# A change to a kernel

A Trainium2 kernel in raw Bass. Each change is traced through the code before it is run; then its result is given, and at the end why.

## The inputs

The reference program's inputs, by name, type and shape:

~~~text
x: float32 [8, 96, 56, 56]
L0_conv_ln1_w: float32 [96]
L0_conv_ln1_b: float32 [96]
L0_conv_w_nnmf: float32 [96, 24, 3, 3]
L0_conv_ln2_w: float32 [96]
L0_conv_ln2_b: float32 [96]
L0_conv_w1: float32 [96, 384]
L0_conv_b1: float32 [384]
L0_conv_w2: float32 [384, 96]
L0_conv_b2: float32 [96]
~~~

## The kernel

This version passes the check below. Parts that the changes do not touch are left out, as marked.

~~~python
import numpy as np
import concourse.bass as bass
from concourse import mybir
from contextlib import ExitStack
N_IMG, C, H, W = 8, 96, 56, 56
GROUPS = 4
CG = C // GROUPS
HID = 384
N_ITER = 25
EPS = 1e-12
LN1_EPS = 1e-6
LN2_EPS = 1e-5
Q = 32
SLOTS = H // 4
WP = W + 2
R_SLOTS = SLOTS + 1
BANK = 512
PLANE, R_PLANE = SLOTS * W, R_SLOTS * W
SPLIT = 7
WP16 = W + 4
H_SCALE, W_SCALE = 2.0 ** 15, 2.0 ** 15
R_SCALE = H_SCALE * W_SCALE
BATCH = 2
N_BATCH = N_IMG // BATCH
PLANES = BATCH * GROUPS
PAIRS = 3
SPARE = -1
ORDER = [("C", 0, 0), ("C", 0, 1), ("T", 1, 0), ("C", 0, 2), ("T", 1, 1), ("C", 0, 3), ("T", 1, 2), ("S", 0, 0),
# ... lines 29 to 31 left out
LAST_ORDER = [step for step in ORDER if step[:2] != ("T", 0)]
# ... lines 33 to 39 left out
def build_nnmf_block(nc, x, ln1_w, ln1_b, w_nnmf, ln2_w, ln2_b, w1, b1, w2, b2, out):
# ... lines 41 to 44 left out
    y_dram = nc.dram_tensor("y_scratch", (N_IMG, C, H, W), f32, kind="Internal").ap()
    n_dram = nc.dram_tensor("n_scratch", (N_IMG, C, H, W), f32, kind="Internal").ap()
# ... lines 47 to 49 left out
    h_first = H_SCALE / C
    h_first_hi = float(np.float16(h_first))
    h_first_lo = float(np.float16(h_first - h_first_hi))
    x_q, y_q, n_q = row_quads(x), row_quads(y_dram), row_quads(n_dram)
    with ExitStack() as ctx:
        def sb(name, shape, dt=f32):
            return ctx.enter_context(nc.sbuf_tensor(name, shape, dt))
        def sem(name):
            return ctx.enter_context(nc.semaphore(name))
        xn = sb("xn", [128, BATCH, GROUPS, R_PLANE])
# ... lines 60 to 63 left out
        r_even = sb("r_even", [128, BATCH, GROUPS, R_SLOTS, WP])
        r_odd = sb("r_odd", [128, BATCH, GROUPS, SLOTS, WP])
        seed = sb("seed", [128, 2, R_PLANE])
        xseed = sb("xseed", [128, 2, R_PLANE])
        usum = sb("usum", [128, BATCH, PLANE])
        norm = sb("norm", [128, BATCH, R_PLANE])
# ... lines 70 to 72 left out
        ln_par = sb("ln_par", [128, 4, GROUPS])
# ... lines 74 to 78 left out
        G_R, G_H, G_X, G_LN1, G_LN2 = range(5)
        guard = sb("guard", [128, len(GUARDS)])
        ps = ctx.enter_context(nc.psum_tensor("ps", [128, 8 * BANK], f32))
# ... lines 82 to 89 left out
        MT_ROWS = 8
        MT = MT_ROWS * W
        xn_flat = xn[:, :, :, :].rearrange("p a g c -> p (a g c)")
        HT = HID // 128
        def carve(start, parts, count):
            return xn_flat[0:parts, start:start + count * MT].rearrange("p (n c) -> p n c", n=count)
        m_n, m_y = carve(0, C, 2), carve(2 * MT, C, 2)
        m_hid, m_out = carve(4 * MT, 128, 2 * HT), carve((4 + 2 * HT) * MT, C, 2)
        def rows(ap):
            return ap.rearrange("p (s w) -> p s w", w=W)
        def unit_slots(unit, slots):
            pair = PAIRS if unit == SPARE else unit % PAIRS
            start = 2 * BANK * pair + BANK - W * (slots - SPLIT)
            return rows(ps[:, start:start + W * slots])
# ... lines 104 to 109 left out
        buffers_cleared = sem("buffers_cleared")
        weight_step = sem("weight_step")
        weights_ready = sem("weights_ready")
        xn_in = sem("xn_in")
# ... lines 114 to 120 stand in the diff
        scaled = sem("scaled")
        affine_done = sem("affine_done")
        x_scaled = sem("x_scaled")
        x_ready = sem("x_ready")
# ... lines 125 to 129 left out
        norm_seed_ready = sem("norm_seed_ready")
        norm_step = sem("norm_step")
        xseed_ready = sem("xseed_ready")
        prod_done = sem("prod_done")
# ... lines 134 to 139 stand in the diff
        u_ready = sem("u_ready")
        part_done = sem("part_done")
        usum_ready = sem("usum_ready")
        h_ready = sem("h_ready")
        h_both = sem("h_both")
        y_ready = sem("y_ready")
        mlp_n_in = [sem("mlp_n_in0"), sem("mlp_n_in1")]
        mlp_y_in = [sem("mlp_y_in0"), sem("mlp_y_in1")]
        hidden_done = sem("hidden_done")
        gelu_done = sem("gelu_done")
        mlp_done = sem("mlp_done")
        out_ready = sem("out_ready")
        out_stored = sem("out_stored")
        block = ctx.enter_context(nc.Block())
        PLANES_PB = N_ITER * PLANES
        HI_PB = PLANES_PB - GROUPS
        H_PB = PLANES_PB + GROUPS
# ... lines 157 to 164 stand in the diff
        NS_PB = HEAD_LOGS + N_ITER * BATCH + BATCH
        LN_STEPS, INV_STEPS = 3, 2
        HEAD_STEPS = BATCH * (LN_STEPS + INV_STEPS)
        STEPS_PB = HEAD_STEPS + N_ITER * BATCH * INV_STEPS + BATCH * LN_STEPS
        WEIGHT_STEPS = 8
        N_PARAM_DMA = 4 * 4 + 4
        LOAD = 16 * 4 * PLANES
# ... lines 172 to 178 stand in the diff
            if n < GROUPS + 2:
                return rows(x_res[:, n - GROUPS, :]), 1
            return r_odd[:, 1, n - GROUPS - 2, :, 1:1 + W], 2
        RESIDUAL_PLANES = (GROUPS, 2, 2)
        def t_rank(image, g):
            return plane_index(image, g) + (PLANES if image == 0 else 0)
        def iterations(eng, body):
# ... lines 186 to 188 left out
        def batches(eng, body):
            with eng.Fori(0, N_BATCH - 1) as b:
                body(b, False)
            body(N_BATCH - 1, True)
        MLP_PAIRS, MLP_TILES = N_IMG // 2, H // MT_ROWS
        def mlp_loop(eng, body):
            with eng.Fori(0, MLP_PAIRS) as m:
                with eng.Fori(0, MLP_TILES) as t:
# ... lines 197 to 202 stand in the diff
            sp.sem_inc(n_stored, PRIMED_DMA)
            sp.wait_ge(w_cleared, 1)
            for g in range(GROUPS):
                sp.dma_start(w_raw[Q * g:Q * g + CG, :],
                             w_nnmf[CG * g:CG * (g + 1)].rearrange("o i a b -> o (i a b)")).then_inc(w_in, 16)
            def load_x(b):
                for image in range(BATCH):
                    for g in range(GROUPS):
                        for j in range(4):
                            q = (j + 1) % 4
                            first = 1 if q == 0 else 0
# ... lines 214 to 233 left out
            def batch(b, last):
                load_residual(b, GROUPS)
                load_residual(b, GROUPS + 1)
                for n in range(GROUPS):
                    sp.wait_ge(conv_done, b * PLANES_PB + ((N_ITER - 1) * PLANES + n + 1))
                    load_residual(b, n)
                for n in range(2):
                    sp.wait_ge(conv_done, b * PLANES_PB + ((N_ITER - 1) * PLANES + GROUPS + n + 1))
                    load_residual(b, GROUPS + 2 + n)
                if not last:
                    sp.wait_ge(ratio_ready, (b + 1) * PLANES_PB)
                    load_x(b + 1)
                for n in range(PLANES):
                    image, g = divmod(n, GROUPS)
                    sp.wait_ge(y_ready, b * PLANES + n + 1)
# ... lines 249 to 272 stand in the diff
            pool.memset(xn[:, :, :, :], 0.0)
            pool.memset(x_res[:, :, :], 0.0).then_inc(buffers_cleared, 1)
            pool.memset(wt_t[:, :, :, :, :, :], 0.0)
            pool.memset(wt_c[:, :, :, :, :], 0.0)
            pool.memset(ln_par[:, :, :], 0.0).then_inc(buffers_cleared, 1)
            for n, eps in enumerate(GUARDS):
                pool.memset(guard[:, n:n + 1], eps)
            pool.memset(h_even[:, :, :, :, :, :].bitcast(f32), 0.0)
            pool.memset(h_odd[:, :, :, :, :, :].bitcast(f32), 0.0).then_inc(buffers_cleared, 1)
            def first_h():
# ... lines 283 to 285 left out
                pool.memset(h_odd[:, 0, :, 1, 1:SLOTS, 2:2 + W], h_first_lo).then_inc(h_set, 1)
            pool.wait_ge(buffers_cleared, 3)
            first_h()
            def xseed_plane(rank, image, g, first=False):
                pool.wait_ge(seed_ready, rank + 1)
                if not first:
                    pool.wait_ge(ratio_ready, rank - 1)
# ... lines 293 to 301 stand in the diff
                        if what == "T":
                            xseed_plane(planes + t_rank(image, g), image, g)
                        elif what == "C" and g == 1:
                            pool.wait_ge(u_ready, planes + (plane_index(image, g) + 1))
                            pool.tensor_tensor(usum[:, image, :], h[:, image, 0, :], h[:, image, 1, :], ALU.add)\
                                .then_inc(part_done, 1)
                        elif what == "C" and g == 2:
                            parts = b * 2 * US_PB + it * (2 * BATCH) + 2 * image
                            pool.wait_ge(u_ready, planes + (plane_index(image, g) + 1))
                            pool.wait_ge(part_done, parts + 1)
                            pool.tensor_tensor(usum[:, image, :], usum[:, image, :], h[:, image, 2, :], ALU.add)\
                                .then_inc(part_done, 1)
                iterations(pool, iteration)
                if not last:
                    first_h()
            batches(pool, batch)
        @block.tensor
# ... lines 319 to 326 stand in the diff
                earlier = 0 if pos >= PAIRS else 1
                what, image, g = order[pos - PAIRS] if pos >= PAIRS else ORDER[pos - PAIRS]
                if what == "T":
                    pe.wait_ge(ratio_ready, planes + (t_rank(image, g) + 1 - earlier * PLANES))
                elif what == "C":
                    pe.wait_ge(u_ready, planes + (plane_index(image, g) + 1))
                else:
                    pe.wait_ge(norm_step, b * STEPS_PB + it * (BATCH * INV_STEPS)
# ... lines 335 to 338 left out
            def ones_sum(unit, slots, srcs, after_each=None, before_each=None):
                for n, src in enumerate(srcs):
                    if before_each:
                        before_each(n)
                    for half in range(2):
                        dst, a, e = bank_part(unit, slots, half)
                        last = pe.matmul(dst, negones[:, :], src[:, a:e, :], start=n == 0, stop=n == len(srcs) - 1,
                                         skip_group_check=True)
                    if after_each:
                        last.then_inc(after_each, 1)
                return last
            def transposed_conv(unit, image, g):
                for half in range(2):
                    dst, a, e = bank_part(unit, R_SLOTS, half)
                    for kx in range(3):
                        col = 1 + 2 - kx
                        for part, (w_part, h_part) in enumerate(((0, 0), (1, 0), (0, 1))):
                            for tile, src in ((0, h_odd), (64, h_even)):
                                last = pe.matmul(dst[tile:tile + 64], wt_t[:, w_part, g, kx, :, :]
# ... lines 358 to 361 left out
                return last
            def conv(unit, image, g):
                for half in range(2):
                    dst, a, e = bank_part(unit, SLOTS, half)
                    for kx in range(3):
                        for tile, src in ((0, r_even), (64, r_odd)):
                            last = pe.matmul(dst[tile:tile + 64], wt_c[:, g, kx, :, :].rearrange("p a b -> p (a b)"),
# ... lines 369 to 391 stand in the diff
                    elif g == 3:
                        pe.wait_ge(ratio_ready, b * PLANES_PB + 1)
                    pe.wait_ge(h_both, b * PLANES_PB + (g + 1))
                    transposed_conv(HEAD_UNITS + g, 0, g).then_inc(recon_done, 1)
# ... lines 396 to 401 stand in the diff
                            pe.wait_ge(h_both, planes + (t_rank(image, g) + 1))
                            transposed_conv(unit, image, g).then_inc(recon_done, 1)
                        elif what == "C":
                            pe.wait_ge(ratio_both, planes + (plane_index(image, g) + 1))
                            conv(unit, image, g).then_inc(conv_done, 1)
                        else:
# ... lines 408 to 417 stand in the diff
                for e in range(2):
                    pe.wait_ge(mlp_n_in[e], 16 * k + 16)
                    for c in range(HT):
                        last = pe.matmul(ps[:, BANK * (HT * e + c):BANK * (HT * e + c) + MT], w1_sb[:, 128 * c:128 * (c + 1)], m_n[:, e, :],
                                         start=True, stop=True)
                    last.then_inc(hidden_done, 1)
                pe.wait_ge(out_ready, PRIMED + 2 * k)
                for e in range(2):
                    pe.wait_ge(gelu_done, 2 * k + (e + 1))
                    for c in range(HT):
                        last = pe.matmul(ps[0:C, BANK * (2 * HT + e):BANK * (2 * HT + e) + MT], w2_sb[:, c, :], m_hid[:, HT * e + c, :],
                                         start=c == 0, stop=c == HT - 1)
                    last.then_inc(mlp_done, 1)
            mlp_loop(pe, tiles)
        @block.scalar
        def _(act):
# ... lines 434 to 436 left out
            act.wait_ge(buffers_cleared, 3)
            for ky in range(3):
                for row in range(2):
                    for g in range(GROUPS):
                        def spread(dst, src, q):
                            return act.activation(
                                dst[Q * q:Q * (q + 1), g, :, row, :],
                                src[Q * g:Q * (g + 1), 3 * Q * ky:3 * Q * (ky + 1)]
                                .rearrange("p (k m) -> p k m", m=Q), ACT.Copy)
                        spread(wt_t[:, 0], w_hi, 1 + row + 1 - ky)
                        spread(wt_t[:, 1], w_lo, 1 + row + 1 - ky)
# ... lines 448 to 453 stand in the diff
                act.activation(dst, dst, ACT.Exp, scale=power).then_inc(signal, 1)
# ... lines 455 to 487 stand in the diff
                        act.wait_ge(ratio_ready, rank - 1)
                    log_exp(log_count, unit_slots(unit, R_SLOTS), rows(seed[:, g % 2, :]), G_R, -1.0, -1.0,
                            seed_ready)
                def ratio_copy(rank, image, g):
                    act.wait_ge(ratio_ready, rank + 1)
                    act.activation(r_odd[0:64, image, g, :, 1:1 + W], r_even[64:128, image, g, 0:SLOTS, 1:1 + W],
                                   ACT.Copy)
                    act.activation(r_odd[64:128, image, g, :, 1:1 + W],
                                   r_even[0:64, image, g, 1:R_SLOTS, 1:1 + W], ACT.Copy).then_inc(ratio_both, 1)
# ... lines 497 to 501 left out
                def iteration(it, order):
                    planes = b * PLANES_PB + it * PLANES
                    logs = b * LOGS_PB + it * LOGS_IT + (HEAD_LOGS + GROUPS)
                    n_log = 0
                    for pos, (what, image, g) in enumerate(order):
                        if what == "T":
                            rank = t_rank(image, g)
                            seed_plane(logs + n_log, planes + rank, LOOP + pos, g)
                            ratio_copy(planes + (rank - 1), *divmod((rank - 1) % PLANES, GROUPS))
                            n_log += 1
                        elif what == "S":
                            act.wait_ge(chan_done, b * US_PB + it * BATCH + (image + 1))
                            norm_seed(logs + n_log, LOOP + pos, SLOTS, image, G_H)
                            n_log += 1
# ... lines 516 to 523 stand in the diff
                act.wait_ge(mlp_done, PRIMED + 2 * k)
                for e in range(2):
                    act.wait_ge(hidden_done, PRIMED + 2 * k + (e + 1))
                    for c in range(HT):
                        last = act.activation(m_hid[:, HT * e + c, :], ps[:, BANK * (HT * e + c):BANK * (HT * e + c) + MT], ACT.Gelu,
                                              bias=b1_sb[:, c:c + 1])
                    last.then_inc(gelu_done, 1)
                out_t = mlp_tiles(out)
                for e in range(2):
                    act.wait_ge(out_ready, PRIMED + 2 * k + (e + 1))
                    act.dma_start(out_t[m, e, t], m_out[:, e, :].rearrange("p (r w) -> p r w", w=W))\
                        .then_inc(out_stored, 16)
            mlp_loop(act, tiles)
        @block.vector
        def _(dve):
# ... lines 539 to 557 left out
            dve.tensor_scalar(w_nrm.rearrange("p (t i) -> p t i", i=Q)[:, :, 0:CG],
                              w_abs.rearrange("p (i t) -> p t i", i=CG), w_inv, None, ALU.mult).then_inc(weight_step, 1)
            dve.wait_ge(weight_step, 5)
            dve.transpose(w_tr, w_nrm).then_inc(weight_step, 1)
            dve.tensor_scalar(w_hi, w_nrm, -W_SCALE, None, ALU.mult).then_inc(weight_step, 1)
            dve.wait_ge(weight_step, 7)
            dve.scalar_tensor_tensor(w_lo, w_nrm, -W_SCALE, w_hi, ALU.mult, ALU.subtract).then_inc(weight_step, 1)
            def inverse(steps, unit, slots, image, guard_value):
                prod, seed_n = unit_slots(unit, slots), rows(norm[:, image, 0:slots * W])
                dve.scalar_tensor_tensor(prod, prod, -guard_value, seed_n, ALU.add, ALU.mult).then_inc(norm_step, 1)
# ... lines 568 to 611 stand in the diff
                    dve.wait_ge(x_scaled, b * PLANES + (image + 1) * GROUPS)
# ... lines 613 to 620 stand in the diff
                    dve.scalar_tensor_tensor(prod, prod, -EPS * R_SCALE, rows(seed[:, g % 2, :]),
                                             ALU.add, ALU.mult).then_inc(prod_done, 1)
                def ratio(rank, unit, image, g):
                    dve.wait_ge(prod_done, rank + 1)
# ... lines 625 to 633 stand in the diff
                    place, group = residual_plane(n)
# ... lines 635 to 640 stand in the diff
                    def split(image, g):
                        n = b * HI_PB + it * PLANES + ((1 - image) * GROUPS + g + 1)
                        high, low = (h_even[:, image, g, part, 0:SLOTS, 2:2 + W] for part in range(2))
                        dve.wait_ge(h_ready, b * H_PB + it * PLANES + ((1 - image) * GROUPS + g + 1))
                        dve.tensor_copy(high, rows(h[:, image, g, :])).then_inc(hi_ready, 1)
                        dve.wait_ge(hi_ready, n)
                        dve.tensor_tensor(low, rows(h[:, image, g, :]), high, ALU.subtract).then_inc(lo_ready, 1)
# ... lines 648 to 650 left out
                        dve.tensor_copy(h_odd[0:64, image, g, :, 1:SLOTS + 1, 2:2 + W],
                                        h_even[64:128, image, g, :, 0:SLOTS, 2:2 + W]).then_inc(h_both, 1)
# ... lines 653 to 657 left out
                    for ahead in range(BATCH):
                        behind = 1 - ahead
                        splits = not (last_iteration and behind == 0)
                        def t_args(image, g):
                            unit = LOOP + order.index(("T", image, g))
# ... lines 663 to 667 left out
                        unit = LOOP + (ORDER.index(("T", ahead, GROUPS - 1)) if ahead else -1)
# ... lines 669 to 675 left out
                        normalise(behind, 2)
                        if splits:
                            split(behind, 2)
                            newton(*t_args(behind, 0), 0)
                        normalise(behind, 3)
# ... lines 681 to 686 stand in the diff
                            rank, unit = t_args(behind, 1)
# ... lines 688 to 695 stand in the diff
                        dve.tensor_tensor(usum[:, ahead, :], usum[:, ahead, :], h[:, ahead, 3, :], ALU.add)\
                            .then_inc(usum_ready, 1)
                        if splits:
# ... lines 699 to 716 stand in the diff
                for e in range(2):
                    dve.wait_ge(mlp_done, PRIMED + 2 * k + (e + 1))
                    dve.wait_ge(mlp_y_in[e], 16 * k + 16)
                    dve.scalar_tensor_tensor(m_out[:, e, :], ps[0:C, BANK * (2 * HT + e):BANK * (2 * HT + e) + MT], b2_sb[:, 0:1], m_y[:, e, :],
                                             ALU.add, ALU.add).then_inc(out_ready, 1)
            mlp_loop(dve, tiles)
# ... lines 723 to 739 left out
~~~

## The check

Each version is built for the chip and then run in the instruction-level simulator with its race detector on. The run must end, and the outputs must be finite and agree with the reference within bounds. A version can fail by a data race, a semaphore race, a deadlock, NaN or inf, wrong values, a read of memory that it has not written, or a refusal by the build. The simulator fills memory that was never written with NaN and refuses most reads of bytes that still belong to an earlier tile.

## Change 1, to the kernel above

~~~diff
--- before.py
+++ after.py
@@ -114,7 +114,9 @@
         x_res_in = [sem("x_res_in0"), sem("x_res_in1"), sem("x_res_in2")]
         y_stored = sem("y_stored")
         n_stored = sem("n_stored")
-        ln_sum_done = sem("ln_sum_done")
+        x_mean_done = sem("x_mean_done")
+        x_sum_done = sem("x_sum_done")
+        y_mean_done = sem("y_mean_done")
         centered = sem("centered")
         squared = sem("squared")
         square_summed = sem("square_summed")
@@ -134,6 +136,7 @@
         hi_ready = sem("hi_ready")
         lo_ready = sem("lo_ready")
         h_set = sem("h_set")
+        h_filled = sem("h_filled")
         first_set = sem("first_set")
         ratio_ready = sem("ratio_ready")
         ratio_both = sem("ratio_both")
@@ -157,8 +160,6 @@
         US_PB = N_ITER * BATCH
         LNS = 2 * BATCH
         LN_PLANES_PB = LNS * GROUPS
-        HEAD_SUMS = 2 * BATCH
-        SUMS_PB = HEAD_SUMS + BATCH
         HEAD_LOGS = 2 * BATCH
         LOGS_IT = PLANES + BATCH
         LOGS_PB = HEAD_LOGS + N_ITER * LOGS_IT + BATCH
@@ -172,7 +173,9 @@
         PRIMED, PRIMED_DMA = 1, 16
         LOOP = HEAD_UNITS + FIRST_UNITS
         TAIL = LOOP + len(LAST_ORDER)
-        HEAD_MEANS, TAIL_MEANS = (SPARE, 1), (TAIL, TAIL + 1)
+        assert TAIL % PAIRS == 0 and LOOP % PAIRS == 1
+        X_MEANS, X_VARIANCES, X_SUMS = (SPARE, 2), (1, 3), (4, 5)
+        Y_MEANS, Y_VARIANCES = (SPARE, TAIL + 1), (TAIL, TAIL + 1)
         def residual_plane(n):
             if n < GROUPS:
                 return r_odd[:, 0, n, :, 1:1 + W], 0
@@ -197,6 +200,13 @@
                     body(m, t, m * MLP_TILES + t)
         def mlp_tiles(t):
             return t.rearrange("(m e) c (t r) w -> m e t c r w", e=2, r=MT_ROWS)
+        def store_n(eng, b):
+            for n in range(PLANES):
+                image, g = divmod(n, GROUPS)
+                eng.wait_ge(affine_done, b * LN_PLANES_PB + PLANES + n + 1)
+                for j in range(4):
+                    eng.dma_start(n_q[b * BATCH + image, g, j],
+                                  r_even[Q * j:Q * j + CG, image, g, 0:SLOTS, 1:1 + W]).then_inc(n_stored, 16)
         @block.sync
         def _(sp):
             sp.sem_inc(y_stored, PRIMED_DMA)
@@ -249,24 +259,23 @@
                     for j in range(4):
                         sp.dma_start(y_q[b * BATCH + image, g, j], rows(h[Q * j:Q * j + CG, image, g, :]))\
                             .then_inc(y_stored, 16)
-                for n in range(PLANES):
-                    image, g = divmod(n, GROUPS)
-                    sp.wait_ge(affine_done, b * LN_PLANES_PB + PLANES + n + 1)
-                    for j in range(4):
-                        sp.dma_start(n_q[b * BATCH + image, g, j],
-                                     r_even[Q * j:Q * j + CG, image, g, 0:SLOTS, 1:1 + W]).then_inc(n_stored, 16)
+                if not last:
+                    store_n(sp, b)
             batches(sp, batch)
-            sp.wait_ge(y_stored, PRIMED_DMA + N_BATCH * LOAD)
-            sp.wait_ge(n_stored, PRIMED_DMA + N_BATCH * LOAD)
             n_t, y_t = mlp_tiles(n_dram), mlp_tiles(y_dram)
-            def tiles(m, t, k):
-                sp.wait_ge(hidden_done, PRIMED + 2 * k)
-                for e in range(2):
-                    sp.dma_start(m_n[:, e, :].rearrange("p (r w) -> p r w", w=W), n_t[m, e, t]).then_inc(mlp_n_in[e], 16)
-                sp.wait_ge(out_ready, PRIMED + 2 * k)
-                for e in range(2):
-                    sp.dma_start(m_y[:, e, :].rearrange("p (r w) -> p r w", w=W), y_t[m, e, t]).then_inc(mlp_y_in[e], 16)
-            mlp_loop(sp, tiles)
+            for m in range(MLP_PAIRS):
+                sp.wait_ge(y_stored, PRIMED_DMA + (m + 1) * LOAD)
+                sp.wait_ge(n_stored, PRIMED_DMA + (m + 1) * LOAD)
+                with sp.Fori(0, MLP_TILES) as t:
+                    k = t + m * MLP_TILES
+                    sp.wait_ge(hidden_done, PRIMED + 2 * k)
+                    for e in range(2):
+                        sp.dma_start(m_n[:, e, :].rearrange("p (r w) -> p r w", w=W), n_t[m, e, t])\
+                            .then_inc(mlp_n_in[e], 16)
+                    sp.wait_ge(out_ready, PRIMED + 2 * k)
+                    for e in range(2):
+                        sp.dma_start(m_y[:, e, :].rearrange("p (r w) -> p r w", w=W), y_t[m, e, t])\
+                            .then_inc(mlp_y_in[e], 16)
             sp.wait_ge(out_stored, PRIMED_DMA + 16 * 2 * MLP_PAIRS * MLP_TILES)
         @block.gpsimd
         def _(pool):
@@ -293,9 +302,14 @@
                 pool.tensor_tensor(xseed[:, g % 2, :], xn[:, image, g, :], seed[:, g % 2, :], ALU.mult)\
                     .then_inc(xseed_ready, 1)
             def batch(b, last):
+                pool.wait_ge(x_ready, b * PLANES + GROUPS)
+                xseed_plane(b * PLANES_PB, 0, 0, True)
+                xseed_plane(b * PLANES_PB + 1, 0, 1, True)
+                pool.memset(h[:, 1, :, :], 1.0)
+                pool.memset(h[:, 0, :, :], h_first).then_inc(h_filled, 1)
                 pool.wait_ge(x_ready, (b + 1) * PLANES)
-                for g in range(GROUPS):
-                    xseed_plane(b * PLANES_PB + g, 0, g, g < 2)
+                xseed_plane(b * PLANES_PB + 2, 0, 2)
+                xseed_plane(b * PLANES_PB + 3, 0, 3)
                 def iteration(it, order):
                     planes = b * PLANES_PB + it * PLANES
                     for what, image, g in order:
@@ -319,8 +333,6 @@
         def _(pe):
             for primed in (hidden_done, mlp_done):
                 pe.sem_inc(primed, PRIMED)
-            pe.wait_ge(weights_ready, 1)
-            pe.wait_ge(buffers_cleared, 3)
             pe.wait_ge(ones_set, 5)
             def unit_free(b, it, order, pos):
                 planes = b * PLANES_PB + it * PLANES
@@ -369,23 +381,28 @@
                                              src[:, image, g, a:e, kx:kx + W],
                                              start=kx == 0, stop=kx == 2, skip_group_check=True)
                 return last
-            def means(units, slots, src, before):
+            def mean(unit, slots, src, before_each, signal):
+                ones_sum(unit, slots, [src(g) for g in range(GROUPS)], before_each=before_each).then_inc(signal, 1)
+            def x_mean(b, image):
+                mean(X_MEANS[image], R_SLOTS, lambda g: rows(xn[:, image, g, :]), None, x_mean_done)
+            def y_mean(b, image):
+                mean(Y_MEANS[image], SLOTS, lambda g: rows(h[:, image, g, :]),
+                     lambda g: pe.wait_ge(y_ready, b * PLANES + (image * GROUPS + g + 1)), y_mean_done)
+            def variance(b, units, slots, ln, image):
+                n = b * LN_PLANES_PB + (ln + image) * GROUPS
+                ones_sum(units[image], slots, [rows(xseed[:, g % 2, 0:slots * W]) for g in range(GROUPS)],
+                         after_each=square_summed, before_each=lambda g: pe.wait_ge(squared, n + g + 1))
+            pe.wait_ge(xn_in, LOAD)
+            for image in range(BATCH):
+                x_mean(0, image)
+            def batch(b, last):
                 for image in range(BATCH):
-                    before(image)
-                    ones_sum(units[image], slots, [src(image, g) for g in range(GROUPS)]).then_inc(ln_sum_done, 1)
-            def variances(b, first, slots, ln):
-                for image in range(BATCH):
-                    n = b * LN_PLANES_PB + (ln + image) * GROUPS
-                    ones_sum(first + image, slots, [rows(xseed[:, g % 2, 0:slots * W]) for g in range(GROUPS)],
-                             after_each=square_summed, before_each=lambda g: pe.wait_ge(squared, n + g + 1))
-            def batch(b, last):
-                pe.wait_ge(xn_in, (b + 1) * LOAD)
-                means(HEAD_MEANS, R_SLOTS, lambda i, g: rows(xn[:, i, g, :]), lambda i: None)
-                variances(b, BATCH, R_SLOTS, 0)
+                    variance(b, X_VARIANCES, R_SLOTS, 0, image)
                 for image in range(BATCH):
                     n = b * LN_PLANES_PB + image * GROUPS
-                    ones_sum(2 * BATCH + image, R_SLOTS, [rows(xn[:, image, g, :]) for g in range(GROUPS)],
-                             before_each=lambda g: pe.wait_ge(affine_done, n + g + 1)).then_inc(ln_sum_done, 1)
+                    ones_sum(X_SUMS[image], R_SLOTS, [rows(xn[:, image, g, :]) for g in range(GROUPS)],
+                             before_each=lambda g: pe.wait_ge(affine_done, n + g + 1)).then_inc(x_sum_done, 1)
+                pe.wait_ge(weights_ready, 1)
                 for g in range(GROUPS):
                     if g in (1, 2):
                         pe.wait_ge(norm_step, b * STEPS_PB + (HEAD_STEPS - (2 - g) * INV_STEPS))
@@ -396,6 +413,8 @@
                 def iteration(it, order):
                     planes = b * PLANES_PB + it * PLANES
                     for pos, (what, image, g) in enumerate(order):
+                        if order is LAST_ORDER and (what, image) == ("S", 1):
+                            y_mean(b, 0)
                         unit_free(b, it, order, pos)
                         unit = LOOP + pos
                         if what == "T":
@@ -408,10 +427,14 @@
                             pe.wait_ge(usum_ready, b * US_PB + it * BATCH + (image + 1))
                             ones_sum(unit, SLOTS, [rows(usum[:, image, :])]).then_inc(chan_done, 1)
                 iterations(pe, iteration)
-                pe.wait_ge(u_ready, (b + 1) * PLANES_PB)
-                means(TAIL_MEANS, SLOTS, lambda i, g: rows(h[:, i, g, :]),
-                      lambda i: pe.wait_ge(y_ready, b * PLANES + (i + 1) * GROUPS))
-                variances(b, TAIL + BATCH, SLOTS, BATCH)
+                variance(b, Y_VARIANCES, SLOTS, BATCH, 0)
+                y_mean(b, 1)
+                if not last:
+                    pe.wait_ge(xn_in, (b + 2) * LOAD)
+                    x_mean(b + 1, 0)
+                variance(b, Y_VARIANCES, SLOTS, BATCH, 1)
+                if not last:
+                    x_mean(b + 1, 1)
             batches(pe, batch)
             pe.wait_ge(scaled, PRIMED + N_BATCH * LN_PLANES_PB)
             def tiles(m, t, k):
@@ -448,6 +471,7 @@
                         last = spread(wt_c, w_tr, 1 + row + ky - 1)
             last.then_inc(weights_ready, 1)
             act.wait_ge(params_in, 16 * N_PARAM_DMA)
+            act.wait_ge(weights_ready, 1)
             def log_exp(log_count, src, dst, eps, factor, power, signal):
                 act.activation(dst, src, ACT.Ln, bias=guard[:, eps:eps + 1], scale=factor).then_inc(log_done, 1)
                 act.wait_ge(log_done, log_count + 1)
@@ -455,33 +479,36 @@
             def norm_seed(log_count, unit, slots, image, eps):
                 log_exp(log_count, unit_slots(unit, slots), rows(norm[:, image, 0:slots * W]), eps, -1.0, -1.0,
                         norm_seed_ready)
-            def layer_norms(b, first_var, slots, ln, log_count, eps, plane, func, first_par):
-                for image in range(BATCH):
-                    for g in range(GROUPS):
-                        n = b * LN_PLANES_PB + (ln + image) * GROUPS + g
-                        act.wait_ge(centered, n + 1)
-                        if image or g >= 2:
-                            act.wait_ge(square_summed, n - 1)
-                        act.activation(rows(xseed[:, g % 2, 0:slots * W]), plane(image, g), ACT.Square)\
-                            .then_inc(squared, 1)
-                for image in range(BATCH):
-                    act.wait_ge(square_summed, b * LN_PLANES_PB + (ln + image + 1) * GROUPS)
-                    log_exp(log_count + image, unit_slots(first_var + image, slots),
-                            rows(norm[:, image, 0:slots * W]), eps, -1.0 / C, -0.5, norm_seed_ready)
-                for image in range(BATCH):
-                    for g in range(GROUPS):
-                        act.wait_ge(scaled, PRIMED + b * LN_PLANES_PB + (ln + image) * GROUPS + g + 1)
-                        act.activation(plane(image, g), plane(image, g), func, scale=ln_par[:, first_par, g:g + 1],
-                                       bias=ln_par[:, first_par + 1, g:g + 1]).then_inc(affine_done, 1)
+            def squares(b, ln, slots, image, plane):
+                for g in range(GROUPS):
+                    n = b * LN_PLANES_PB + (ln + image) * GROUPS + g
+                    act.wait_ge(centered, n + 1)
+                    if ln + image or g >= 2:
+                        act.wait_ge(square_summed, n - 1)
+                    act.activation(rows(xseed[:, g % 2, 0:slots * W]), plane(image, g), ACT.Square)\
+                        .then_inc(squared, 1)
+            def deviation_seed(b, ln, slots, image, units, log_count, eps):
+                act.wait_ge(square_summed, b * LN_PLANES_PB + (ln + image + 1) * GROUPS)
+                log_exp(log_count + image, unit_slots(units[image], slots), rows(norm[:, image, 0:slots * W]), eps,
+                        -1.0 / C, -0.5, norm_seed_ready)
+            def affine(b, ln, image, plane, func, first_par):
+                for g in range(GROUPS):
+                    act.wait_ge(scaled, PRIMED + b * LN_PLANES_PB + (ln + image) * GROUPS + g + 1)
+                    act.activation(plane(image, g), plane(image, g), func, scale=ln_par[:, first_par, g:g + 1],
+                                   bias=ln_par[:, first_par + 1, g:g + 1]).then_inc(affine_done, 1)
             def batch(b, last):
                 act.wait_ge(h_set, b + 1)
                 act.activation(h_odd[64:128, 0, :, :, 0, 2:2 + W], h_even[0:64, 0, :, :, 0, 2:2 + W], ACT.Copy)
                 act.activation(h_odd[0:64, 0, :, :, SLOTS, 2:2 + W], h_even[64:128, 0, :, :, SLOTS - 1, 2:2 + W],
                                ACT.Copy).then_inc(h_both, GROUPS)
-                layer_norms(b, BATCH, R_SLOTS, 0, b * LOGS_PB, G_LN1, lambda i, g: rows(xn[:, i, g, :]), ACT.Relu, 0)
+                x_plane = lambda i, g: rows(xn[:, i, g, :])
                 for image in range(BATCH):
-                    act.wait_ge(ln_sum_done, b * SUMS_PB + BATCH + image + 1)
-                    norm_seed(b * LOGS_PB + BATCH + image, 2 * BATCH + image, R_SLOTS, image, G_X)
+                    squares(b, 0, R_SLOTS, image, x_plane)
+                    deviation_seed(b, 0, R_SLOTS, image, X_VARIANCES, b * LOGS_PB, G_LN1)
+                for image in range(BATCH):
+                    affine(b, 0, image, x_plane, ACT.Relu, 0)
+                    act.wait_ge(x_sum_done, b * BATCH + image + 1)
+                    norm_seed(b * LOGS_PB + BATCH + image, X_SUMS[image], R_SLOTS, image, G_X)
                 def seed_plane(log_count, rank, unit, g, first=False):
                     act.wait_ge(recon_done, rank + 1)
                     if not first:
@@ -516,8 +543,16 @@
                         if order is LAST_ORDER and (what, image, g) == ("T", 1, GROUPS - 1):
                             ratio_copy(planes + rank, image, g)
                 iterations(act, iteration)
-                layer_norms(b, TAIL + BATCH, SLOTS, BATCH, (b + 1) * LOGS_PB - BATCH, G_LN2,
-                            lambda i, g: r_even[:, i, g, 0:SLOTS, 1:1 + W], ACT.Identity, 2)
+                n_plane = lambda i, g: r_even[:, i, g, 0:SLOTS, 1:1 + W]
+                logs = (b + 1) * LOGS_PB - BATCH
+                squares(b, BATCH, SLOTS, 0, n_plane)
+                deviation_seed(b, BATCH, SLOTS, 0, Y_VARIANCES, logs, G_LN2)
+                squares(b, BATCH, SLOTS, 1, n_plane)
+                affine(b, BATCH, 0, n_plane, ACT.Identity, 2)
+                deviation_seed(b, BATCH, SLOTS, 1, Y_VARIANCES, logs, G_LN2)
+                affine(b, BATCH, 1, n_plane, ACT.Identity, 2)
+                if last:
+                    store_n(act, b)
             batches(act, batch)
             act.preload_act_table(ACT.Gelu)
             def tiles(m, t, k):
@@ -568,44 +603,41 @@
                 dve.wait_ge(norm_step, steps + 1)
                 dve.scalar_tensor_tensor(seed_n, prod, 2.0, seed_n, ALU.add, ALU.mult).then_inc(norm_step, 1)
                 dve.wait_ge(norm_step, steps + 2)
-            def centre(mean_units, slots, sums, src, dst):
-                for image in range(BATCH):
-                    dve.wait_ge(ln_sum_done, sums + image + 1)
-                    for g in range(GROUPS):
-                        dve.scalar_tensor_tensor(dst(image, g), unit_slots(mean_units[image], slots), 1.0 / C,
-                                                 src(image, g), ALU.mult, ALU.add).then_inc(centered, 1)
-            def scale_to_unit(first_var, slots, seeds, steps, eps, dst):
-                for image in range(BATCH):
-                    y, s = (rows(t[:, image, 0:slots * W]) for t in (norm, seed))
-                    dve.wait_ge(norm_seed_ready, seeds + image + 1)
-                    dve.tensor_tensor(s, y, y, ALU.mult).then_inc(norm_step, 1)
-                    dve.wait_ge(norm_step, steps + image * LN_STEPS + 1)
-                    dve.scalar_tensor_tensor(s, unit_slots(first_var + image, slots), -C * eps, s,
-                                             ALU.add, ALU.mult).then_inc(norm_step, 1)
-                    dve.wait_ge(norm_step, steps + image * LN_STEPS + 2)
-                    dve.scalar_tensor_tensor(y, s, 3.0 * C, y, ALU.add, ALU.mult).then_inc(norm_step, 1)
-                    dve.wait_ge(norm_step, steps + image * LN_STEPS + 3)
-                    for g in range(GROUPS):
-                        dve.scalar_tensor_tensor(dst(image, g), dst(image, g), 0.5 / C, y,
-                                                 ALU.mult, ALU.mult).then_inc(scaled, 1)
+            def centre(units, slots, image, count, signal, src, dst):
+                dve.wait_ge(signal, count + image + 1)
+                for g in range(GROUPS):
+                    dve.scalar_tensor_tensor(dst(image, g), unit_slots(units[image], slots), 1.0 / C,
+                                             src(image, g), ALU.mult, ALU.add).then_inc(centered, 1)
+            def scale_to_unit(units, slots, image, seeds, steps, eps, dst):
+                y, s = (rows(t[:, image, 0:slots * W]) for t in (norm, seed))
+                dve.wait_ge(norm_seed_ready, seeds + image + 1)
+                dve.tensor_tensor(s, y, y, ALU.mult).then_inc(norm_step, 1)
+                dve.wait_ge(norm_step, steps + image * LN_STEPS + 1)
+                dve.scalar_tensor_tensor(s, unit_slots(units[image], slots), -C * eps, s,
+                                         ALU.add, ALU.mult).then_inc(norm_step, 1)
+                dve.wait_ge(norm_step, steps + image * LN_STEPS + 2)
+                dve.scalar_tensor_tensor(y, s, 3.0 * C, y, ALU.add, ALU.mult).then_inc(norm_step, 1)
+                dve.wait_ge(norm_step, steps + image * LN_STEPS + 3)
+                for g in range(GROUPS):
+                    dve.scalar_tensor_tensor(dst(image, g), dst(image, g), 0.5 / C, y,
+                                             ALU.mult, ALU.mult).then_inc(scaled, 1)
             def xn_plane(image, g):
                 return rows(xn[:, image, g, :])
             def normalise(image, g):
                 dve.scalar_tensor_tensor(h[:, image, g, :], h[:, image, g, :], H_SCALE, norm[:, image, 0:PLANE],
                                          ALU.mult, ALU.mult).then_inc(h_ready, 1)
             def batch(b, last):
+                dve.wait_ge(xn_in, (b + 1) * LOAD)
+                for image in range(BATCH):
+                    centre(X_MEANS, R_SLOTS, image, b * BATCH, x_mean_done, xn_plane, xn_plane)
                 dve.wait_ge(weights_ready, 1)
-                dve.wait_ge(xn_in, (b + 1) * LOAD)
-                centre(HEAD_MEANS, R_SLOTS, b * SUMS_PB, xn_plane, xn_plane)
-                dve.wait_ge(y_stored, PRIMED_DMA + b * LOAD)
-                dve.memset(h[:, 0, :, :], h_first)
-                dve.memset(h[:, 1, :, :], 1.0)
-                scale_to_unit(BATCH, R_SLOTS, b * NS_PB, b * STEPS_PB, LN1_EPS, xn_plane)
                 for image in range(BATCH):
+                    scale_to_unit(X_VARIANCES, R_SLOTS, image, b * NS_PB, b * STEPS_PB, LN1_EPS, xn_plane)
+                def inverse_x_sum(image):
                     dve.wait_ge(norm_seed_ready, b * NS_PB + (BATCH + image + 1))
-                    inverse(b * STEPS_PB + (BATCH * LN_STEPS + image * INV_STEPS), 2 * BATCH + image, R_SLOTS, image,
+                    inverse(b * STEPS_PB + (BATCH * LN_STEPS + image * INV_STEPS), X_SUMS[image], R_SLOTS, image,
                             EPS)
-                    dve.wait_ge(n_stored, PRIMED_DMA + b * LOAD)
+                def normalise_x(image):
                     for g in range(GROUPS):
                         dve.scalar_tensor_tensor(xn[:, image, g, :], xn[:, image, g, :], R_SCALE, norm[:, image, :],
                                                  ALU.mult, ALU.mult).then_inc(x_scaled, 1)
@@ -613,8 +645,6 @@
                     dve.memset(xn[0:Q, image, :, 0:W], 0.0)
                     dve.memset(xn[Q:2 * Q, image, :, PLANE:R_PLANE], 0.0)
                     dve.memset(xn[2 * Q:4 * Q, image, :, PLANE:R_PLANE], 0.0).then_inc(x_ready, GROUPS)
-                dve.memset(norm[:, 1, 0:PLANE], 1.0 / C).then_inc(first_set, 1)
-                dve.wait_ge(first_set, b + 1)
                 def newton(rank, unit, g):
                     prod = unit_slots(unit, R_SLOTS)
                     dve.wait_ge(seed_ready, rank + 1)
@@ -625,9 +655,21 @@
                     dve.wait_ge(xseed_ready, rank + 1)
                     dve.scalar_tensor_tensor(r_even[:, image, g, :, 1:1 + W], unit_slots(unit, R_SLOTS), 2.0,
                                              rows(xseed[:, g % 2, :]), ALU.add, ALU.mult).then_inc(ratio_ready, 1)
-                for g in range(GROUPS - 1):
+                def first_ratio(g):
                     newton(b * PLANES_PB + g, HEAD_UNITS + g, g)
                     ratio(b * PLANES_PB + g, HEAD_UNITS + g, 0, g)
+                inverse_x_sum(0)
+                dve.wait_ge(y_stored, PRIMED_DMA + b * LOAD)
+                dve.wait_ge(n_stored, PRIMED_DMA + b * LOAD)
+                normalise_x(0)
+                inverse_x_sum(1)
+                first_ratio(0)
+                first_ratio(1)
+                normalise_x(1)
+                dve.memset(norm[:, 1, 0:PLANE], 1.0 / C).then_inc(first_set, 1)
+                dve.wait_ge(first_set, b + 1)
+                dve.wait_ge(h_filled, b + 1)
+                first_ratio(2)
                 def residual(n):
                     image, g = divmod(n, GROUPS)
                     dve.wait_ge(h_ready, b * H_PB + (N_ITER * PLANES - GROUPS + n + 1))
@@ -635,6 +677,10 @@
                     dve.wait_ge(x_res_in[group], (b + 1) * (16 * 4 * RESIDUAL_PLANES[group]))
                     dve.scalar_tensor_tensor(rows(h[:, image, g, :]), rows(h[:, image, g, :]), 1.0 / H_SCALE, place,
                                              ALU.mult, ALU.add).then_inc(y_ready, 1)
+                def n_plane(image, g):
+                    return r_even[:, image, g, 0:SLOTS, 1:1 + W]
+                def centre_y(image):
+                    centre(Y_MEANS, SLOTS, image, b * BATCH, y_mean_done, lambda i, g: rows(h[:, i, g, :]), n_plane)
                 def iteration(it, order):
                     planes = b * PLANES_PB + it * PLANES
                     last_iteration = order is LAST_ORDER
@@ -681,6 +727,9 @@
                         if splits:
                             rank, unit = t_args(behind, 0)
                             ratio(rank, unit, behind, 0)
+                        else:
+                            residual(0)
+                            residual(1)
                         product(ahead, 2)
                         if splits:
                             split(behind, 3)
@@ -688,8 +737,8 @@
                             newton(rank, unit, 1)
                             ratio(rank, unit, behind, 1)
                         else:
-                            for n in range(GROUPS):
-                                residual(n)
+                            residual(2)
+                            residual(3)
                         product(ahead, 3)
                         dve.wait_ge(part_done, b * 2 * US_PB + it * (2 * BATCH) + 2 * (ahead + 1))
                         dve.wait_ge(u_ready, planes + (plane_index(ahead, 3) + 1))
@@ -699,18 +748,21 @@
                             rank, unit = t_args(behind, 2)
                             newton(rank, unit, 2)
                             ratio(rank, unit, behind, 2)
+                        else:
+                            centre_y(0)
                         dve.wait_ge(norm_seed_ready, b * NS_PB + it * BATCH + (HEAD_LOGS + ahead + 1))
                         inverse(b * STEPS_PB + it * (BATCH * INV_STEPS) + (HEAD_STEPS + ahead * INV_STEPS),
                                 LOOP + order.index(("S", ahead, 0)), SLOTS, ahead, EPS * H_SCALE)
                 iterations(dve, iteration)
-                for g in range(GROUPS):
+                normalise(1, 0)
+                for g in range(1, GROUPS):
                     normalise(1, g)
-                for n in range(GROUPS, PLANES):
-                    residual(n)
-                n_plane = lambda i, g: r_even[:, i, g, 0:SLOTS, 1:1 + W]
-                centre(TAIL_MEANS, SLOTS, b * SUMS_PB + HEAD_SUMS, lambda i, g: rows(h[:, i, g, :]), n_plane)
-                scale_to_unit(TAIL + BATCH, SLOTS, (b + 1) * NS_PB - BATCH, (b + 1) * STEPS_PB - BATCH * LN_STEPS,
-                              LN2_EPS, n_plane)
+                    residual(GROUPS + g - 1)
+                residual(PLANES - 1)
+                centre_y(1)
+                for image in range(BATCH):
+                    scale_to_unit(Y_VARIANCES, SLOTS, image, (b + 1) * NS_PB - BATCH,
+                                  (b + 1) * STEPS_PB - BATCH * LN_STEPS, LN2_EPS, n_plane)
             batches(dve, batch)
             def tiles(m, t, k):
                 dve.wait_ge(out_stored, PRIMED_DMA + 16 * 2 * k)
~~~

### Trace

1. The diff in order.
   - Semaphores: `ln_sum_done` splits into `x_mean_done`, `x_sum_done`, `y_mean_done`; `h_filled` is new.
   - Constants: `HEAD_SUMS`, `SUMS_PB` go. New units are `X_MEANS = (SPARE, 2)`, `X_VARIANCES = (1, 3)`, `X_SUMS = (4, 5)`, `Y_MEANS = (SPARE, TAIL + 1)`, `Y_VARIANCES = (TAIL, TAIL + 1)`.
   - `store_n` runs on sync for all batches but the last, on scalar for the last. Sync's MLP loads wait per pair on `y_stored`, `n_stored`.
   - gpsimd starts `xseed_plane` at half of `x_ready` and fills `h`.
   - tensor: `mean`, `variance`, `x_mean`, `y_mean` are reordered, and next-batch means move into the tail. The waits on `weights_ready` and `buffers_cleared` leave the start.
   - scalar: `layer_norms` splits into `squares`, `deviation_seed`, `affine`.
   - vector: `centre`, `scale_to_unit` per image; the head and tail are interleaved; residuals move earlier.

2. PSUM pairs. `unit_slots` uses `unit % PAIRS`, and SPARE gives pair 3. The new assert fixes `TAIL % 3 == 0`; X means are pairs 3 and 2, X variances 1 and 0, X sums 1 and 2. Y means are pairs 3 and 1, and Y variances 0 and 1. The two images of Y thus reuse pair 1 for a mean and for a variance.

3. Head. Is pair 1 free for `X_SUMS[0]`? PE's first sum waits `affine_done` for image 0, which follows `scaled`, which follows vector's read of variance unit 1. `X_SUMS[1]` in pair 2 overwrites `X_MEANS[1]`, read by `centre` long before. The first convolution in pair 0 follows the image 1 sum, hence the read of unit 3. Convolutions g=1 and g=2 wait for `HEAD_STEPS - 2` and `HEAD_STEPS`, which are the ends of the two inverses. Closed.

4. Head, gpsimd. `pool.wait_ge(x_ready, b * PLANES + GROUPS)` is met by `normalise_x(0)` with its memsets. Could `xseed` still hold squares that PE is reading? Vector reaches `normalise_x(0)` only after both `scale_to_unit` calls, whose seeds wait for all `square_summed`. Both slots are free. The `h` memsets follow vector's `y_stored` wait through `x_ready`, and vector waits `h_filled` before any update of `h`. Closed.

5. Does the new head order deadlock? Vector runs `inverse_x_sum(1)` and then `first_ratio(0)`. That needs `seed_ready` and `xseed_ready`, fed by scalar (behind PE's `recon_done`) and by gpsimd with only half of `x_ready`. No cycle shows in the printed lines.

6. `n_stored` from two queues. Batch 2's stores must be complete before scalar's batch 3 stores, or a wait could be met by a mixture. Vector waits `n_stored >= 16 + 3 * LOAD` in batch 3 before `normalise_x(0)`, and `affine_done` of the tail follows that. The same wait covers reuse of `r_even`. Sync's wait for pair m therefore means batch m landed.

7. MLP loads into `xn` while the last tail runs: sync has waited for all `y_ready` of the batch, so every `xseed` read of `xn` is past. In the last batch no `x_mean` of a next batch is issued. Carve ends at 12 * 448 = 5376 of 6720 elements. Closed.

8. Tail, pair 3. `y_mean(b, 0)` goes there before the last `S`. It waits `y_ready` for image 0, and vector issues `residual(0..3)` before `product(ahead, 3)`, so no cycle. `x_mean(b + 1, 0)` rewrites pair 3 after `variance(..., 0)`, which waited for all four `squared`, hence all four `centered` of image 0. That makes vector's reads of the mean complete.

9. Tail, pair 0 and pair 2. `Y_VARIANCES[0]` is written after `centered` of image 0, which vector issues after `product(1, 3)`, so earlier convolution results are consumed. `x_mean(b + 1, 1)` in pair 2 follows `variance` of image 1, after the last `inverse`. Closed.

10. Tail, pair 1. PE issues `y_mean(b, 1)` into unit `TAIL + 1`, then (not last) `x_mean(b + 1, 0)`, then `variance(b, Y_VARIANCES, SLOTS, BATCH, 1)` into unit `TAIL + 1` again. Both have `SLOTS` = 14 rows, so both cover the same columns: start 1024 + 512 - 56 * 7 = 1144, length 784. Vector's `centre_y(1)` reads this unit four times, once per g, each followed by `centered` + 1.

11. What holds PE's first variance matmul until the fourth read? Take b = 0: n = (2 + 1) * 4 = 12. PE's `before_each(0)` waits `squared >= 13`. Scalar makes increment 13 after `centered >= 13` and `square_summed >= 11`. `centered` 13 is the g = 0 read alone; reads for g = 1, 2, 3 make 14, 15, 16. `square_summed` 11 concerns image 0. So PE may issue `start=True` into the unit while vector still reads the mean for g = 1..3.

12. Could another wait order it? Between `y_mean(b, 1)` and the variance, PE waits only `xn_in`, which does not depend on vector's centring. Scalar's `squares` for image 1 follows only `deviation_seed` of image 0. In the last batch there is no `x_mean` between either. Nothing orders the accesses. The Trainium skill's PSUM page says a TensorE write and a VectorE read in one bank and quadrant at once raise a collision, and the hardware does not arbitrate.

13. Does timing hide it? By the Vector and Scalar pages, a PSUM-source vector op of 784 fp32 elements runs at about one per cycle, near 0.8 to 0.9 µs, and one ScalarE Square of that size takes a similar time. The variance write thus becomes possible around the g = 2 read, with g = 3 still to come. The overlap is likely in practice, and planes g = 2, 3 could also be centred by a variance sum. The previous code used units `TAIL`, `TAIL + 1` for means and `TAIL + 2`, `TAIL + 3` for variances, so image 1's mean was never overwritten by its own variance.

14. Weighing. Head order, DMA counts and `h` filling close. The reuse of unit `TAIL + 1` for both mean and variance of image 1 leaves an unordered PE write against vector reads, met at the end of batch 0. Wrong values would follow from the same fault, but the race detector should report the access first. The forecast is a data race in PSUM.

Verdict before the run: it fails with a data race (chance of passing: 4 in 100).

### Result

The version failed with a data race.

~~~text
PsumBankConflict: PSUM bank conflict (core 0): PE WRITE(ps) and the earlier DVE READ(ps) both use PSUM bank 2, partitions 0-31, and nothing orders them: the earlier instruction is DVE instruction #1811 and engine PE is only synchronized with DVE instructions through #1808.
Prior Instruction I-4772 : DVE TensorScalarPtr out=[dt.float32@r_even_set+6091:[[6960, 128], [58, 14], [1, 56]]] in=[dt.float32@ps_set+1144:[[4096, 128], [1, 784]], 0.010416666666666666, dt.float32@h_set+5488:[[6272, 128], [1, 784]]] op0=AluOpType.mult reverse0=False op1=AluOpType.add reverse1=False apply_transpose=False is_tensor_scalar_addr=False is_scalar_tensor_tensor=True is_tensor_tensor_scan=False negate_second_output=False  update:S[centered]++1
Current Instruction I-2194 :  PE Matmult wait:S[squared]>=R[PE_tmp_2191] out=[dt.float32@ps_set+1144:[[4096, 128], [1, 392]]] in=[dt.float32@xseed_set:[[1680, 128], [1, 392]], dt.float32@negones_set:[[128, 128], [1, 128]]] start_tensor_calc=True stop_tensor_calc=False tile_size=(128, 128) tile_position=(0, 0) 
~~~

## Trying a fix

Steps 10 to 12 found this. PE's `squared` wait lets I-2194 write `ps_set+1144` in bank 2, pair 1, while DVE #1811 reads image 1's mean there; PE knows DVE only through #1808. Image 1's mean needs another free pair: pair 2, unit `TAIL + 2`.

~~~diff
--- before.py
+++ after.py
@@ -176,5 +176,5 @@
         assert TAIL % PAIRS == 0 and LOOP % PAIRS == 1
         X_MEANS, X_VARIANCES, X_SUMS = (SPARE, 2), (1, 3), (4, 5)
-        Y_MEANS, Y_VARIANCES = (SPARE, TAIL + 1), (TAIL, TAIL + 1)
+        Y_MEANS, Y_VARIANCES = (SPARE, TAIL + 2), (TAIL, TAIL + 1)
         def residual_plane(n):
             if n < GROUPS:
~~~

`y_mean(b, 1)` writes pair 2 after `y_ready` for image 1, which follows the last `inverse`. `x_mean(b + 1, 1)` reuses the pair only after all four `squared`, hence all `centered` reads. Image 1's variance keeps pair 1 alone until the next head, whose `squared` wait follows its readers. No count changes. The left-out `bank_part` likely maps units like `unit_slots`; a later fault in the tail or the MLP could still show. Chance of passing: 87 in 100.

The patched version passed the check.

The pass confirms that pair 2 for image 1's mean removes the conflict, in every batch of the check, and no deadlock or wrong value followed; the patched version was not run on a chip. The patch cures the fault: it adds no wait and gives up no overlap or part of the change. The forecast's `bank_part` was a guess at left-out lines. The printed unit assignments show no other place to mend.

## Why change 1 failed

The rule that decides the case is that a PSUM value may be overwritten only after its last read, and a TensorE write must be ordered against every VectorE read in the same bank and quadrant; a wait that covers the first of four reads is not enough. It rests on the PSUM page of the Trainium skill: a TensorE write and a VectorE read in one bank and quadrant at the same time collide, without arbitration.

Before the change, image 1's mean and variance had the units `TAIL + 1` and `TAIL + 3`. Pair 0 held image 0's mean and later image 1's variance, but every read of that mean preceded image 1's first `centered`.

On a chip the read could return wrong data and the run end with the collision error when they overlap (not run).

The trace in hindsight. Steps 10 to 12 decided it: one unit given twice, and a first `squared` that rests on the g = 0 read alone.

Step 2 says "The two images of Y thus reuse pair 1"; only image 1 does, for its mean and its variance, as step 10 then states.

Step 3's "first convolution in pair 0" rests on `HEAD_UNITS`, whose value is not printed, and step 9 leans on the end of `ORDER`, also left out. Step 13's timing is an estimate; the failing run shows missing order, not overlap or wrong values.

That run stopped at the conflict, in the tail of batch 0, and left the doubts closed in steps 3 to 9 open for what comes after it. The patched version, which keeps the new head, the split stores and the rest of the tail, passed with them in place.

To carry over. When PSUM units are reassigned so that a sum's result and a later sum share banks, count how many reads of the old result the later matmul's first wait really covers; a per-plane wait reached through another engine may cover only the first.
